# A change to a kernel

A Trainium2 kernel in raw Bass for eight cores. Each change is traced through the code before it is run; then its result is given, and at the end why.

## The inputs

From the reference program:

~~~python
kernel_name = 'mk_sandwich_d1_jaxref_2048_1ad3da'
def setup_inputs(seed: int = 0):
    np.random.seed(seed)
    _w = jnp.asarray
    def _L0_attn_setup():
        import jax, jax.numpy as jnp
        import numpy as np
        HIDDEN_DIM = 2048
        NUM_HEADS = 16
        HEAD_DIM = HIDDEN_DIM // NUM_HEADS
        key = jax.random.key(seed)
        ks = jax.random.split(key, 5)
        B, S, D = (1, 2048, HIDDEN_DIM)
        scale = 1.0 / np.sqrt(D)
        return {'x': jax.random.normal(ks[0], (B, S, D), dtype=jnp.float32), 'w_q': jax.random.normal(ks[1], (D, D), dtype=jnp.float32) * scale, 'w_k': jax.random.normal(ks[2], (D, D), dtype=jnp.float32) * scale, 'w_v': jax.random.normal(ks[3], (D, D), dtype=jnp.float32) * scale, 'w_o': jax.random.normal(ks[4], (D, D), dtype=jnp.float32) * scale}
    _L0_attn_in = _L0_attn_setup()
    def _L0_ffn_setup():
        import jax, jax.numpy as jnp
        import numpy as np
        DIM_IN = 2048
        DIM_HIDDEN = 8192
        key = jax.random.key(seed)
        k_x, k_g, k_u, k_d = jax.random.split(key, 4)
        s_in = 1.0 / np.sqrt(DIM_IN)
        s_hid = 1.0 / np.sqrt(DIM_HIDDEN)
        x = jax.random.normal(k_x, (4, 2048, DIM_IN), dtype=jnp.float32)
        w_gate = jax.random.uniform(k_g, (DIM_HIDDEN, DIM_IN), jnp.float32, -s_in, s_in)
        w_up = jax.random.uniform(k_u, (DIM_HIDDEN, DIM_IN), jnp.float32, -s_in, s_in)
        w_down = jax.random.uniform(k_d, (DIM_IN, DIM_HIDDEN), jnp.float32, -s_hid, s_hid)
        return {'x': x, 'w_gate': w_gate, 'w_up': w_up, 'w_down': w_down}
    _L0_ffn_in = _L0_ffn_setup()
    _d = {
        "L0_attn_x": _L0_attn_in["x"],
        "L0_attn_w_q": _L0_attn_in["w_q"],
        "L0_attn_w_k": _L0_attn_in["w_k"],
        "L0_attn_w_v": _L0_attn_in["w_v"],
        "L0_attn_w_o": _L0_attn_in["w_o"],
        "L0_ffn_w_gate": _L0_ffn_in["w_gate"],
        "L0_ffn_w_up": _L0_ffn_in["w_up"],
        "L0_ffn_w_down": _L0_ffn_in["w_down"],
    }
    _x0 = _d["L0_attn_x"]
    _d["L0_attn_x"] = jax.random.normal(jax.random.fold_in(jax.random.key(seed), 1), (4, 2048, 2048), dtype=_x0.dtype)
    del _x0
    return _d
~~~

## The kernel

This version passes the check below.

~~~python
import contextlib
import numpy as np
import concourse.bass as bass
import concourse.mybir as mybir
from concourse.bass_utils import run_bass_kernel_spmd
F32 = mybir.dt.float32
BF16 = mybir.dt.bfloat16
U8 = mybir.dt.uint8
AF = mybir.ActivationFunctionType
ALU = mybir.AluOpType
D = 2048
S = 2048
NQ = 1024
H = 16
NKC = 16
NTC = 16
NQC = 8
NHC = 64
EPS = 1e-5
QK = float(np.float32(1.0) / np.float32(np.sqrt(128.0)))
SH = 3.0
LN1T_O = 0
VT_O = 65536
OT_O = 131072
W_O = 163840
R_O = W_O + 12288
C_O = R_O + 34816
class Ctr:
    __slots__ = ("s", "n")
    def __init__(self, s):
        self.s = s
        self.n = 0
class Buf:
    __slots__ = ("h", "wid")
    def __init__(self, h, wid):
        self.h = h
        self.wid = wid
    def __call__(self, off, *dims):
        return bass.AP(self.h, off, [[self.wid, 128]] + [list(d) for d in dims])
    def r(self, off, n):
        return bass.AP(self.h, off, [[self.wid, 128], [1, n]])
def build_nc():
    nc = bass.Bass("TRN2", target_bir_lowering=False)
    xb = nc.dram_tensor("xb", [S, D], F32, kind="ExternalInput").ap()
    wq = nc.dram_tensor("wq", [H, 128, D], F32, kind="ExternalInput").ap()
    wk = nc.dram_tensor("wk", [H, 128, D], F32, kind="ExternalInput").ap()
    wv = nc.dram_tensor("wv", [4, 4, 128, D], F32, kind="ExternalInput").ap()
    wo = nc.dram_tensor("wo", [NKC, 128, D], F32, kind="ExternalInput").ap()
    wg = nc.dram_tensor("wg", [NHC, 128, D], F32, kind="ExternalInput").ap()
    wu = nc.dram_tensor("wu", [NHC, 128, D], F32, kind="ExternalInput").ap()
    wd = nc.dram_tensor("wd", [4, 16, 128, D], F32, kind="ExternalInput").ap()
    idn = nc.dram_tensor("idn", [128, 128], F32, kind="ExternalInput").ap()
    x2s = nc.dram_tensor("x2s", [NQ, D], F32).ap()
    out = nc.dram_tensor("out", [NQ, D], F32, kind="ExternalOutput").ap()
    es = contextlib.ExitStack()
    def at(name, off, wid, dt):
        with contextlib.ExitStack() as st:
            if off:
                st.enter_context(nc.sbuf_tensor("pad_" + name, [128, off], U8))
            h = st.enter_context(nc.sbuf_tensor(name, [128, wid], dt))
        return Buf(h, wid)
    PS = Buf(es.enter_context(nc.psum_tensor("ps", [128, 4096], F32)), 4096)
    LN1T = at("ln1t", LN1T_O, 32768, BF16)
    VT = at("vt", VT_O, 32768, BF16)
    OT = at("ot", OT_O, 16384, BF16)
    XS = [at("xs%d" % i, o, 2048, F32) for i, o in enumerate(
        (OT_O, OT_O + 8192, OT_O + 16384, VT_O + 49152, VT_O + 57344))]
    XN = at("xn", OT_O + 24576, 4096, BF16)
    W = at("w", W_O, 6144, BF16)
    WV = at("wvs", R_O, 16384, BF16)
    KT = at("kt", R_O, 4096, BF16)
    QT = at("qt", R_O + 8192, 2048, BF16)
    PT = at("pt", R_O + 12288, 5120, BF16)
    TA = at("ta", R_O + 22528, 1024, BF16)
    TB = at("tb", R_O + 24576, 1024, BF16)
    RB = at("rb", R_O + 26624, 1024, BF16)
    REC = at("rec", R_O + 28672, 512, F32)
    PVC = at("pvc", R_O + 30720, 1024, F32)
    TC0 = at("tc0", OT_O + 30720, 1024, BF16)
    IDENT = at("ident", C_O, 128, BF16)
    ONES = at("ones", C_O + 256, 128, BF16)
    ST = at("st", C_O + 512, 48, F32)
    MV = at("mv", C_O + 704, 8, F32)
    SDV = at("sdv", C_O + 736, 8, F32)
    FS = at("fs", C_O + 768, 192, F32)
    KON = at("kon", C_O + 1536, 2, F32)
    WO = [at("wo0", VT_O, 8192, BF16), at("wo1", VT_O + 16384, 8192, BF16),
          at("wo2", VT_O + 32768, 8192, BF16)]
    WOL = [at("wo12", W_O + 8192, 2048, BF16), at("wo13", W_O, 2048, BF16),
           at("wo14", LN1T_O + 12288, 2048, BF16), at("wo15", W_O + 4096, 2048, BF16)]
    XR = at("xr", LN1T_O + 16384, 6144, F32)
    XN3 = at("xn3", LN1T_O + 40960, 6144, BF16)
    TT = at("tt", LN1T_O + 53248, 2048, F32)
    LN3T = at("ln3t", R_O, 16384, BF16)
    WE = [at("we%d" % i, W_O + 4096 * i, 2048, BF16) for i in range(3)]
    WE += [at("we%d" % (3 + i), OT_O + 4096 * i, 2048, BF16) for i in range(3)]
    WX = [at("wx%d" % i, LN1T_O + 4096 * i, 2048, BF16) for i in range(3)]
    SIL = at("sil", OT_O + 12288, 2048, F32)
    RING = at("ring", OT_O, 16384, BF16)
    GA = at("ga", VT_O, 32768, BF16)
    GB = at("gb", LN1T_O, 32768, BF16)
    FO = at("fo", R_O, 12288, BF16)
    X2 = [at("x2_0", R_O + 24576, 2048, F32), at("x2_1", W_O, 2048, F32)]
    X2 += [at("x2_%d" % (2 + i), VT_O + 8192 * i, 2048, F32) for i in range(6)]
    def G(hc, off, n):
        return GA.r(1024 * hc + off, n) if hc < 32 else GB.r(1024 * (hc - 32) + off, n)
    def C(name):
        return Ctr(es.enter_context(nc.semaphore(name)))
    ops = {"t": [], "v": [], "s": [], "g": [], "y": []}
    past = {}
    def op(e, f, ctr=None, k=1):
        if ctr is None:
            ops[e].append(f)
            return None
        ctr.n += k
        ops[e].append(lambda eng, f=f, s=ctr.s, k=k: f(eng).then_inc(s, k))
        return ctr, ctr.n
    def wt(e, *toks):
        for tok in toks:
            if tok is None:
                continue
            c, v = tok
            if past.get((e, c), 0) >= v:
                continue
            past[(e, c)] = v
            ops[e].append(lambda eng, s=c.s, v=v: eng.wait_ge(s, v))
    def dma(e, dst, src, ctr):
        return op(e, lambda eng: eng.dma_start(dst, src), ctr, 16)
    def mm(dst, lhsT, rhs, start, stop, ctr=None):
        return op("t", lambda e: e.matmul(dst, lhsT, rhs, start=start, stop=stop), ctr)
    def act(dst, src, fn, ctr, bias=0.0, scale=1.0):
        return op("s", lambda e: e.activation(dst, src, fn, bias=bias, scale=scale), ctr)
    def copy_s(dst, src, ctr):
        return op("s", lambda e: e.activation(dst, src, AF.Copy), ctr)
    def tadd(dst, a, b, ctr):
        def f(e):
            with nc.allow_low_precision("bf16 softmax denominator tree"):
                return e.tensor_tensor(dst, a, b, ALU.add)
        return op("v", f, ctr)
    dI = C("dI")
    vK = C("vK")
    k_ident = dma("g", IDENT.r(0, 128), idn[:, :], dI)
    op("v", lambda e: e.memset(ONES.r(0, 128), 1.0))
    op("v", lambda e: e.memset(KON.r(0, 1), EPS))
    k_const = op("v", lambda e: e.memset(KON.r(1, 1), -SH), vK)
    wt("s", k_const)
    EPSC = KON.r(0, 1)
    NEGSH = KON.r(1, 1)
    dX = [C("dX%d" % i) for i in range(5)]
    dWV = [[C("dWV%d%d" % (i, c)) for c in range(4)] for i in range(2)]
    dW = [C("dW%d" % i) for i in range(3)]
    vB = C("vB")
    vM = C("vM")
    sSD = C("sSD")
    vRS = C("vRS")
    vXN = C("vXN")
    tT = C("tT")
    sT = C("sT")
    tV = C("tV")
    sV = C("sV")
    tG = C("tG")
    x_in, aggr, xnorm, xt_pe, lnt = {}, {}, {}, {}, {}
    bank_free = {b: None for b in range(8)}
    def x_load(tc):
        if tc >= 5:
            wt("y", xnorm[tc - 5])
        x_in[tc] = dma("y", XS[tc % 5].r(0, 2048), xb[tc * 128:(tc + 1) * 128, :], dX[tc % 5])
    def row_aggr(p):
        wt("v", (vB, vB.n))
        return op("v", lambda e: e.bn_aggr(MV.r(p * 2, 2), ST.r(p * 24, 24)), vM)
    def row_rstd(p, tok):
        wt("s", tok)
        sd = act(SDV.r(p * 2, 1), MV.r(p * 2 + 1, 1), AF.Sqrt, sSD, bias=EPSC)
        wt("v", sd)
        rs = op("v", lambda e: e.reciprocal(SDV.r(p * 2 + 1, 1), SDV.r(p * 2, 1)), vRS)
        wt("v", rs)
        return rs
    def x_stats(tc):
        p, xs = tc % 2, XS[tc % 5]
        wt("v", x_in[tc], aggr.get(tc - 2))
        for c in range(4):
            op("v", lambda e, c=c: e.bn_stats(ST.r(p * 24 + c * 6, 6), xs.r(c * 512, 512)), vB)
        aggr[tc] = row_aggr(p)
    def x_norm(tc):
        p, xs = tc % 2, XS[tc % 5]
        row_rstd(p, aggr[tc])
        if tc >= 2:
            wt("v", xt_pe[tc - 2])
        xnorm[tc] = op("v", lambda e: e.tensor_scalar(
            XN.r(p * 2048, 2048), xs.r(0, 2048), MV.r(p * 2, 1), SDV.r(p * 2 + 1, 1),
            ALU.subtract, ALU.mult), vXN)
    def x_transpose(tc):
        if tc == 0:
            wt("t", k_ident)
        wt("t", xnorm[tc])
        for q in range(4):
            wt("t", bank_free[q])
            for i in range(4):
                kc = 4 * q + i
                tok = mm(PS.r(q * 512 + i * 128, 128), XN.r((tc % 2) * 2048 + kc * 128, 128),
                         IDENT.r(0, 128), True, True, tT if i == 3 else None)
            wt("s", tok)
            bank_free[q] = copy_s(LN1T(4 * q * 2048 + tc * 128, (2048, 4), (1, 128)),
                                  PS(q * 512, (128, 4), (1, 128)), sT)
        xt_pe[tc] = tok
        lnt[tc] = bank_free[3]
    wv_in = {}
    def wv_load(g, after=(None, None, None, None)):
        for c in range(4):
            if g >= 2:
                wt("g", v_pe[(NTC - 1, g - 2)])
            wt("g", after[c])
            wv_in[(g, c)] = dma("g", WV.r((g % 2) * 8192 + c * 2048, 2048), wv[g, c, :, :], dWV[g % 2][c])
    v_pe = {}
    v_sb = {}
    v_bank = {}
    def v_part(tc, g, c):
        if c == 0:
            v_bank[(tc, g)] = 4 + len(v_bank) % 4
            wt("t", lnt[tc], bank_free[v_bank[(tc, g)]])
        b = v_bank[(tc, g)]
        wt("t", wv_in[(g, c)])
        for kc in range(4 * c, 4 * c + 4):
            tok = mm(PS.r(b * 512, 512), LN1T.r(kc * 2048 + tc * 128, 128),
                     WV.r((g % 2) * 8192 + kc * 512, 512), kc == 0, kc == NKC - 1,
                     tV if kc == NKC - 1 else None)
        if c == 3:
            v_pe[(tc, g)] = tok
    def v_out(tc, g):
        b = v_bank[(tc, g)]
        wt("s", v_pe[(tc, g)])
        bank_free[b] = v_sb[g] = copy_s(VT.r(g * 8192 + tc * 512, 512), PS.r(b * 512, 512), sV)
    def v_proj(tc, g):
        for c in range(4):
            v_part(tc, g, c)
        v_out(tc, g)
    w_in = {}
    w_done = {}
    def w_load(m):
        wt("g", w_done.get(m - 3))
        src = wq if m % 2 == 0 else wk
        w_in[m] = dma("g", W.r((m % 3) * 2048, 2048), src[m // 2, :, :], dW[m % 3])
    def x_norm_behind(tc):
        if tc < NTC:
            x_stats(tc)
        x_norm(tc - 1)
        if tc + 4 < NTC:
            x_load(tc + 4)
    for tc in range(5):
        x_load(tc)
    wv_load(0)
    x_stats(0)
    for tc in range(4):
        x_norm_behind(tc + 1)
        x_transpose(tc)
        if tc:
            for t in range(tc):
                v_part(t, 0, tc - 1)
            for c in range(tc):
                v_part(tc, 0, c)
    for tc in (4, 5):
        x_norm_behind(tc + 1)
        x_transpose(tc)
        for t in (2 * tc - 8, 2 * tc - 7):
            v_part(t, 0, 3)
            v_out(t, 0)
    x_norm_behind(7)
    for k in range(4, NTC):
        if k + 2 < NTC:
            x_transpose(k + 2)
        v_proj(k, 0)
        if k + 4 <= NTC:
            x_norm_behind(k + 4)
    wv_load(1, [x_in[tc] for tc in (7, 9, 11, 13)])
    wt("g", x_in[NTC - 1])
    for m in range(3):
        w_load(m)
    for g in (1, 2, 3):
        if g >= 2:
            wv_load(g)
        for tc in range(NTC):
            v_proj(tc, g)
    sG = C("sG")
    tS = C("tS")
    sE = C("sE")
    tPV = C("tPV")
    sPV = C("sPV")
    vT = C("vT")
    vR = C("vR")
    tD = C("tD")
    vRec = C("vRec")
    vO = C("vO")
    tO = C("tO")
    dWO = [C("dWO%d" % i) for i in range(7)]
    k_sb, q_sb = {}, {}
    rot = [0]
    def next_bank():
        rot[0] += 1
        return 6 + (rot[0] - 1) % 2
    def proj_group(h, gi):
        b = next_bank()
        m = 2 * h if gi < 2 else 2 * h + 1
        t0 = 512 * gi if gi < 2 else 512 * (gi - 2)
        for kc in range(NKC):
            if kc == 0:
                wt("t", bank_free[b], w_in[m])
            last = kc == NKC - 1
            tok = mm(PS.r(b * 512, 512), W.r((m % 3) * 2048 + kc * 128, 128),
                     LN1T.r(kc * 2048 + t0, 512), kc == 0, last, tG if last else None)
            if last:
                w_done[m] = tok
                wt("s", tok)
                if gi < 2:
                    dst = QT.r((h % 2) * 1024 + t0, 512)
                else:
                    dst = KT.r((h % 2) * 2048 + t0, 512)
                bank_free[b] = copy_s(dst, PS.r(b * 512, 512), sG)
                if gi < 2:
                    q_sb[(h, gi)] = bank_free[b]
                else:
                    k_sb[(h, gi - 2)] = bank_free[b]
            yield
    exp_tok, pv_tok, tree_tok, sum_tok, pvc_tok, o_tok = {}, {}, {}, {}, {}, {}
    def scores(h, i):
        pr = i % 2
        if i == 0:
            wt("t", q_sb[(h, 0)], q_sb[(h, 1)])
            wt("t", bank_free[0], bank_free[1])
        if i == 1:
            wt("t", bank_free[2], bank_free[3])
        if i % 4 == 0:
            wt("t", k_sb[(h, i // 4)])
        n = 16 * h + i
        if n >= 2:
            wt("t", exp_tok[n - 2])
        for hf in range(2):
            tok = mm(PS.r(pr * 1024 + hf * 512, 512), KT.r((h % 2) * 2048 + i * 128, 128),
                     QT.r((h % 2) * 1024 + hf * 512, 512), True, True, tS if hf else None)
        wt("s", tok)
        if n >= 5:
            wt("s", pv_tok[n - 5], tree_tok[(n - 5) // 2])
        exp_tok[n] = act(PT.r((n % 5) * 1024, 1024), PS.r(pr * 1024, 1024), AF.Exp, sE,
                         bias=NEGSH, scale=QK)
        bank_free[2 * pr] = bank_free[2 * pr + 1] = exp_tok[n]
    def pv(h, i):
        n = 16 * h + i
        if i == 0:
            wt("t", v_sb[h // 4], bank_free[4], bank_free[5])
        wt("t", exp_tok[n])
        for hf in range(2):
            tok = mm(PS.r((4 + hf) * 512, 512), VT.r((h // 4) * 8192 + i * 512 + (h % 4) * 128, 128),
                     PT.r((n % 5) * 1024 + hf * 512, 512), i == 0, i == 15, tPV if hf else None)
        pv_tok[n] = tok
        if i == 15:
            wt("s", tok)
            if h >= 1:
                wt("s", o_tok[(h - 1, 1)])
            pvc_tok[h] = copy_s(PVC.r(0, 1024), PS.r(2048, 1024), sPV)
            bank_free[4] = bank_free[5] = pvc_tok[h]
    def tree(h, i):
        n = 16 * h + i
        r = i // 4
        dst = TA if i % 4 == 1 else TB
        wt("v", exp_tok[n], (vT, vT.n), (vR, vR.n))
        tree_tok[n // 2] = tadd(dst.r(0, 1024), PT.r(((n - 1) % 5) * 1024, 1024),
                                PT.r((n % 5) * 1024, 1024), vT)
        if i % 4 != 3:
            return
        wt("v", tree_tok[n // 2])
        part = tadd((TC0 if r == 0 else TA).r(0, 1024), TA.r(0, 1024), TB.r(0, 1024), vT)
        if r == 0:
            return
        wt("v", part)
        if r == 1 and h >= 1:
            wt("v", den_tok[(h - 1, 1)])
        sum_tok[h] = tadd(RB.r(0, 1024), (TC0 if r == 1 else RB).r(0, 1024), TA.r(0, 1024), vR)
    den_tok = {}
    def denominators(h, hf, b):
        wt("t", sum_tok[h], bank_free[b])
        den_tok[(h, hf)] = tok = mm(PS.r(b * 512, 512), ONES.r(0, 128), RB.r(hf * 512, 512), True, True, tD)
        wt("v", tok, (vO, vO.n))
        bank_free[b] = rec = op("v", lambda e: e.reciprocal(REC.r(0, 512), PS.r(b * 512, 512)), vRec)
        wt("v", rec, pvc_tok[h])
        o_tok[(h, hf)] = op("v", lambda e: e.tensor_tensor(
            OT.r(h * 1024 + hf * 512, 512), PVC.r(hf * 512, 512), REC.r(0, 512), ALU.mult), vO)
    wo_in = {}
    def wo_load(c, tok):
        wt("g", tok)
        wo_in[c] = dma("g", WO[c](0, (2048, 4), (1, 2048)),
                       bass.AP(wo.tensor, c * 4 * 128 * D, [[D, 128], [128 * D, 4], [1, D]]), dWO[c])
    def wo_last(kc, tok):
        wt("g", tok)
        wo_in[kc] = dma("g", WOL[kc - 12].r(0, 2048), wo[kc, :, :], dWO[kc - 9])
    def wo_at(kc, j):
        return WO[kc // 4].r((kc % 4) * 2048 + j * 512, 512) if kc < 12 else WOL[kc - 12].r(j * 512, 512)
    o_pe = {}
    def o_bank(n):
        if n in (6, 7):
            return n - 6
        return [6, 7, 2, 3, 4, 5][(n if n < 6 else n - 8) % 6]
    def oproj(n, kc):
        qc, j = n // 4, n % 4
        b = o_bank(n)
        if kc == 0:
            wt("t", bank_free[b])
        wt("t", wo_in[kc // 4 if kc < 12 else kc], o_tok[(kc, 0 if qc < 4 else 1)])
        tok = mm(PS.r(b * 512, 512), OT.r(kc * 1024 + qc * 128, 128),
                 wo_at(kc, j), kc == 0, kc == NKC - 1,
                 tO if kc == NKC - 1 else None)
        if kc == NKC - 1:
            o_pe[n] = tok
    for gi in range(4):
        for _ in proj_group(0, gi):
            pass
    w_load(3)
    def fill_of(h):
        for hh, gi in ((h, 4), (h, 5), (h + 1, 0), (h + 1, 1), (h + 1, 2), (h + 1, 3)):
            if hh == H:
                break
            yield from proj_group(hh, gi)
            if gi == 5 and h + 2 < H:
                w_load(2 * h + 4)
            if gi == 1 and h + 2 < H:
                w_load(2 * h + 5)
            if gi == 5 and h == H - 2:
                wo_last(12, w_done[2 * h + 1])
            if gi == 1 and h == H - 2:
                wo_last(13, w_done[2 * h + 2])
            if gi == 5 and h == H - 1:
                wo_last(14, w_done[2 * h + 1])
                wo_last(15, w_done[2 * h + 1])
        if h == H - 1:
            for n in (0, 1):
                for kc in range(14):
                    oproj(n, kc)
                    yield
    FILL = [6, 5, 5, 6, 5, 5, 8, 8, 6, 5, 5, 6, 5, 5, 8, 8]
    LASTFILL = [6, 5, 5, 6, 5, 5, 3, 3, 3, 3, 3, 3, 3, 3, 2, 2]
    for h in range(H):
        fills = FILL if h < H - 1 else LASTFILL
        fill = fill_of(h)
        for i in range(16):
            scores(h, i)
            if h >= 1 and i in (3, 6):
                denominators(h - 1, 0 if i == 3 else 1, next_bank())
            for _ in range(fills[i]):
                next(fill, None)
            if i >= 2:
                pv(h, i - 2)
            elif h >= 1:
                pv(h - 1, 14 + i)
            if i % 2:
                tree(h, i)
            if i == 1 and h in (4, 8, 12):
                wo_load(h // 4 - 1, pv_tok[16 * h - 1])
        next(fill, None)
    oproj(0, 14)
    pv(H - 1, 14)
    oproj(1, 14)
    pv(H - 1, 15)
    for n in (2, 3):
        for kc in range(15):
            oproj(n, kc)
        denominators(H - 1, n - 2, n - 2)
    for kc in range(15):
        oproj(4, kc)
    dXR = [C("dXR%d" % i) for i in range(3)]
    dXS = [C("dXS%d" % i) for i in range(3)]
    vP = C("vP")
    sTT = C("sTT")
    vAd = C("vAd")
    vN3 = C("vN3")
    tT3 = C("tT3")
    sT3 = C("sT3")
    dWE = [C("dWE%d" % i) for i in range(9)]
    xr_in, x2_st, n3_tok, t3_pe, add_tok = {}, {}, {}, {}, {}
    ln3 = {}
    def xr_load(qc):
        sl = qc % 3
        if qc >= 3:
            wt("y", x2_st[qc - 3], n3_tok[qc - 3])
        else:
            wt("y", w_done[2 * H - 1])
        xr_in[qc] = dma("y", XR.r(sl * 2048, 2048), xb[qc * 128:(qc + 1) * 128, :], dXR[sl])
    def o_stats(n):
        b = o_bank(n)
        wt("v", o_pe[n])
        op("v", lambda e: e.bn_stats(ST.r((n % 4) * 6, 6), PS.r(b * 512, 512)), vB)
    def o_chain(qc):
        sl, p = qc % 3, qc % 2
        rs = row_rstd(0, row_aggr(0))
        nm = op("v", lambda e: e.tensor_scalar(MV.r(4, 1), MV.r(0, 1), SDV.r(1, 1), -1.0, ALU.mult, ALU.mult), vP)
        wt("s", nm)
        tt = {}
        for j in ((2, 3, 0, 1) if qc == 1 else range(4)):
            n = 4 * qc + j
            wt("s", add_tok.get((qc - 1, j)))
            b = o_bank(n)
            tt[j] = act(TT.r(j * 512, 512), PS.r(b * 512, 512), AF.Identity, sTT,
                          bias=MV.r(4, 1), scale=SDV.r(1, 1))
            bank_free[b] = tt[j]
        wt("v", xr_in[qc])
        def add(j):
            wt("v", tt[j])
            o = sl * 2048 + j * 512
            add_tok[(qc, j)] = op("v", lambda e: e.tensor_tensor(
                XR.r(o, 512), XR.r(o, 512), TT.r(j * 512, 512), ALU.add), vAd)
        def stats(j):
            wt("v", add_tok[(qc, j)])
            op("v", lambda e: e.bn_stats(ST.r(24 + j * 6, 6), XR.r(sl * 2048 + j * 512, 512)), vB)
        add(0)
        add(1)
        stats(0)
        add(2)
        stats(1)
        add(3)
        stats(2)
        stats(3)
        wt("y", add_tok[(qc, 3)])
        x2_st[qc] = dma("y", x2s[qc * 128:(qc + 1) * 128, :], XR.r(sl * 2048, 2048), dXS[sl])
    def o_norm(qc):
        sl = qc % 3
        row_rstd(1, row_aggr(1))
        if qc >= 3:
            wt("v", t3_pe[qc - 3])
        n3_tok[qc] = op("v", lambda e: e.tensor_scalar(
            XN3.r(sl * 2048, 2048), XR.r(sl * 2048, 2048), MV.r(2, 1), SDV.r(3, 1),
            ALU.subtract, ALU.mult), vN3)
        if qc + 3 < NQC:
            xr_load(qc + 3)
    def t3(qc, q):
        b = q % 2
        wt("t", n3_tok[qc], bank_free[b])
        for i in range(4):
            kc = 4 * q + i
            tok = mm(PS.r(b * 512 + i * 128, 128), XN3.r((qc % 3) * 2048 + kc * 128, 128),
                     IDENT.r(0, 128), True, True, tT3 if i == 3 else None)
        t3_pe[qc] = tok
        wt("s", tok)
        bank_free[b] = copy_s(LN3T(4 * q * 1024 + qc * 128, (1024, 4), (1, 128)),
                              PS(b * 512, (128, 4), (1, 128)), sT3)
        ln3[qc] = bank_free[b]
    we_in, we_done = {}, {}
    def we_buf(m):
        return WX[m] if m < 3 else WE[m % 6]
    def we_load(m, tok=None):
        wt("g", tok, we_done.get(m - 6) if m >= 9 else None)
        src = wg if m % 2 == 0 else wu
        we_in[m] = dma("g", we_buf(m).r(0, 2048), src[m // 2, :, :], dWE[m if m < 3 else 3 + m % 6])
    for qc in range(3):
        xr_load(qc)
    for m in range(3):
        we_load(m, w_done[2 * H - 1])
    for n in range(5):
        oproj(n, 15)
        o_stats(n)
        if n == 3:
            o_chain(0)
    t3_at = [(qc, q) for qc in range(NQC) for q in range(4)]
    for n in range(5, 4 * NQC):
        qc, j = n // 4, n % 4
        if n >= 10:
            t3(*t3_at.pop(0))
        for kc in range(NKC):
            oproj(n, kc)
        o_stats(n)
        if j == 1:
            o_norm(qc - 1)
        if j == 3:
            o_chain(qc)
    o_norm(NQC - 1)
    for m in range(3, 9):
        we_load(m, o_pe[4 * NQC - 1])
    tE = C("tE")
    sS = C("sS")
    vG = C("vG")
    e_n = [0]
    sil_free = {}
    e_pe = [None]
    def eproj(hc, kind, hf, banks):
        m = 2 * hc + kind
        b = banks[e_n[0] % len(banks)]
        e_n[0] += 1
        wt("t", we_in[m], bank_free[b], ln3[4 * hf + 3])
        for kc in range(NKC):
            last = kc == NKC - 1
            tok = mm(PS.r(b * 512, 512), we_buf(m).r(kc * 128, 128),
                     LN3T.r(kc * 1024 + hf * 512, 512), kc == 0, last, tE if last else None)
        we_done[m] = e_pe[0] = tok
        return b, tok
    def gated(hc, hf, gb, ub):
        sl = (2 * hc + hf) % 4
        wt("s", gb[1], sil_free.get(sl))
        bank_free[gb[0]] = sil = act(SIL.r(sl * 512, 512), PS.r(gb[0] * 512, 512), AF.Silu, sS)
        wt("v", ub[1], sil)
        bank_free[ub[0]] = sil_free[sl] = op("v", lambda e: e.tensor_tensor(
            G(hc, hf * 512, 512), SIL.r(sl * 512, 512), PS.r(ub[0] * 512, 512), ALU.mult), vG)
        return sil_free[sl]
    B6 = [6, 7, 2, 3, 4, 5]
    B8 = [0, 1, 2, 3, 4, 5, 6, 7]
    for hf in range(2):
        for hc in range(4):
            if hf == 0 and hc:
                t3(*t3_at.pop(0))
            gb = eproj(hc, 0, hf, B6)
            if hf == 0 and t3_at:
                t3(*t3_at.pop(0))
            ub = eproj(hc, 1, hf, B6)
            if hf == 0 and t3_at and hc < 3:
                t3(*t3_at.pop(0))
            gated(hc, hf, gb, ub)
    for m in range(9, 14):
        we_load(m)
    e_n[0] = 0
    for hc in range(4, NHC):
        if hc == 32:
            for qc in range(NQC):
                wt("v", x2_st[qc])
        gbs = [eproj(hc, 0, hf, B8) for hf in range(2)]
        ubs = [eproj(hc, 1, hf, B8) for hf in range(2)]
        for hf in range(2):
            g_tok = gated(hc, hf, gbs[hf], ubs[hf])
        for m in (2 * hc + 6, 2 * hc + 7):
            if m < 2 * NHC:
                we_load(m)
    dRG = [C("dRG%d" % i) for i in range(8)]
    dX2s = [C("dY%d" % i) for i in range(NQC)]
    dO = [C("dO%d" % i) for i in range(NQC)]
    tF = C("tF")
    tFq = C("tFq")
    sF = C("sF")
    vF = C("vF")
    sX = C("sX")
    vY = C("vY")
    SLOT = [5, 6, 7, 0, 1, 2, 3, 4]
    ring_in, ring_done = {}, {}
    def ring_load(n):
        if n < 3:
            wt("g", o_pe[4 * NQC - 1])
        elif n < 8:
            wt("g", e_pe[0], g_tok)
        else:
            wt("g", ring_done[n - 8])
        ring_in[n] = dma("g", RING.r(SLOT[n % 8] * 2048, 2048), wd[n // 16, n % 16, :, :], dRG[n % 8])
    def x2_load(qc, tok):
        wt("y", tok, x2_st[qc])
        return dma("y", X2[qc].r(0, 2048), x2s[qc * 128:(qc + 1) * 128, :], dX2s[qc])
    for n in range(8):
        ring_load(n)
    x2_in = {0: x2_load(0, e_pe[0]), 1: x2_load(1, e_pe[0])}
    def fmm(j, n, i, qc, ctr=None):
        hc = 4 * (n % 16) + i
        return mm(PS.r(qc * 512, 512), G(hc, qc * 128, 128), RING.r(SLOT[n % 8] * 2048 + i * 512, 512),
                  hc == 0, hc == NHC - 1, ctr)
    late = [b for pair in (gbs, ubs) for b, _ in pair]
    early = [b for b in range(8) if b not in late] + late
    for j in range(4):
        X = 2 if j < 3 else 7
        for q in range(16 - X):
            n = 16 * j + q
            wt("t", ring_in[n])
            for i in range(4):
                for qc in (early if j == q == i == 0 else range(NQC)):
                    if q == 0 and i == 0:
                        wt("t", bank_free[qc])
                    tok = fmm(j, n, i, qc, tFq if (i == 3 and qc == NQC - 1) else None)
            ring_done[n] = tok
            if n + 8 < 64:
                ring_load(n + 8)
            if j == 3 and q == 8:
                wt("y", ring_in[63])
                for qc in range(2, NQC):
                    x2_in[qc] = x2_load(qc, ring_done[16 * j + 5])
        if j == 0:
            wt("t", g_tok)
        for q in range(16 - X, 16):
            wt("t", ring_in[16 * j + q])
        for qc in range(NQC):
            for q in range(16 - X, 16):
                n = 16 * j + q
                for i in range(4):
                    end = q == 15 and i == 3
                    tok = fmm(j, n, i, qc, tF if end else (tFq if qc == NQC - 1 and i == 3 else None))
                if qc == NQC - 1:
                    ring_done[n] = tok
            done = tok
            wt("v", done)
            st = op("v", lambda e, qc=qc, j=j: e.bn_stats(FS.r(qc * 24 + j * 6, 6), PS.r(qc * 512, 512)), vB)
            if j < 3:
                wt("s", st)
                bank_free[qc] = copy_s(FO.r(qc * 1536 + j * 512, 512), PS.r(qc * 512, 512), sF)
                continue
            p = qc % 2
            wt("v", st)
            ag = op("v", lambda e, qc=qc, p=p: e.bn_aggr(MV.r(p * 2, 2), FS.r(qc * 24, 24)), vM)
            row_rstd(p, ag)
            nm = op("v", lambda e, p=p: e.tensor_scalar(
                MV.r(4 + p, 1), MV.r(p * 2, 1), SDV.r(p * 2 + 1, 1), -1.0, ALU.mult, ALU.mult), vP)
            wt("s", nm, x2_in[qc])
            hi = act(X2[qc].r(1024, 1024), X2[qc].r(1024, 1024), AF.Identity, sX, bias=MV.r(4 + p, 1))
            wt("v", (sF, sF.n), x2_in[qc])
            def scaled(o, w, src, p=p, qc=qc):
                return op("v", lambda e: e.scalar_tensor_tensor(
                    X2[qc].r(o, w), src, SDV.r(p * 2 + 1, 1), X2[qc].r(o, w), ALU.mult, ALU.add), vY)
            lo = scaled(0, 1024, FO.r(qc * 1536, 1024))
            wt("s", lo)
            lo = act(X2[qc].r(0, 1024), X2[qc].r(0, 1024), AF.Identity, sX, bias=MV.r(4 + p, 1))
            wt("v", hi)
            scaled(1024, 512, FO.r(qc * 1536 + 1024, 512))
            hi = scaled(1536, 512, PS.r(qc * 512, 512))
            for o, tok in ((0, lo), (1024, hi)):
                wt("y", tok)
                dma("y", out[qc * 128:(qc + 1) * 128, o:o + 1024], X2[qc].r(o, 1024), dO[qc])
        if j < 3:
            for n in (16 * j + 14, 16 * j + 15):
                ring_load(n + 8)
    for qc in range(NQC):
        wt("y", (dO[qc], 32))
    with nc.Block() as block:
        @block.tensor
        def _(eng):
            for f in ops["t"]:
                f(eng)
        @block.vector
        def _(eng):
            for f in ops["v"]:
                f(eng)
        @block.scalar
        def _(eng):
            for f in ops["s"]:
                f(eng)
        @block.gpsimd
        def _(eng):
            for f in ops["g"]:
                f(eng)
        @block.sync
        def _(eng):
            for f in ops["y"]:
                f(eng)
    es.close()
    return nc
_NC_CACHE = [None]
def _layouts(w_q, w_k, w_v, w_o, w_gate, w_up, w_down):
    def rows(wm, n):
        return np.ascontiguousarray(wm.reshape(n, 128, NKC, 128).transpose(0, 3, 2, 1)).reshape(n, 128, D)
    wv_t = np.ascontiguousarray(
        w_v.reshape(4, 512, 4, 4, 128).transpose(0, 2, 4, 3, 1)).reshape(4, 4, 128, D)
    wo_t = np.ascontiguousarray(w_o.reshape(D, NKC, 128).transpose(1, 2, 0))
    wd_t = np.ascontiguousarray(
        w_down.reshape(4, 512, 16, 4, 128).transpose(0, 2, 4, 3, 1)).reshape(4, 16, 128, D)
    return rows(w_q, H), rows(w_k, H), wv_t, wo_t, rows(w_gate, NHC), rows(w_up, NHC), wd_t
def kernel(L0_attn_x, L0_attn_w_q, L0_attn_w_k, L0_attn_w_v, L0_attn_w_o,
           L0_ffn_w_gate, L0_ffn_w_up, L0_ffn_w_down):
    x = np.asarray(L0_attn_x, dtype=np.float32)
    wq_t, wk_t, wv_t, wo_t, wg_t, wu_t, wd_t = _layouts(
        np.asarray(L0_attn_w_q, np.float32), np.asarray(L0_attn_w_k, np.float32),
        np.asarray(L0_attn_w_v, np.float32), np.asarray(L0_attn_w_o, np.float32),
        np.asarray(L0_ffn_w_gate, np.float32), np.asarray(L0_ffn_w_up, np.float32),
        np.asarray(L0_ffn_w_down, np.float32))
    if _NC_CACHE[0] is None:
        _NC_CACHE[0] = build_nc()
    nc = _NC_CACHE[0]
    shared = {"wq": wq_t, "wk": wk_t, "wv": wv_t, "wo": wo_t, "wg": wg_t, "wu": wu_t, "wd": wd_t,
              "idn": np.eye(128, dtype=np.float32)}
    in_maps = []
    for core in range(8):
        b, half = core // 2, core % 2
        own = x[b, half * NQ:(half + 1) * NQ, :]
        oth = x[b, (1 - half) * NQ:(2 - half) * NQ, :]
        m = dict(shared)
        m["xb"] = np.ascontiguousarray(np.concatenate([own, oth], axis=0))
        in_maps.append(m)
    res = run_bass_kernel_spmd(nc, in_maps, core_ids=list(range(8)))
    full = np.empty((4, S, D), np.float32)
    for core in range(8):
        b, half = core // 2, core % 2
        full[b, half * NQ:(half + 1) * NQ, :] = res.results[core]["out"]
    return full
~~~

## The check

Each version is built for the chip and then run in the instruction-level simulator with its race detector on. The run must end, and the outputs must be finite and agree with the reference within bounds. A version can fail by a data race, a semaphore race, a deadlock, NaN or inf, wrong values, a read of memory that it has not written, or a refusal by the build. The simulator fills memory that was never written with NaN and refuses most reads of bytes that still belong to an earlier tile.

## Change 1, to the kernel above

~~~diff
--- before.py
+++ after.py
@@ -83,7 +83,7 @@
     MV = at("mv", C_O + 704, 8, F32)
     SDV = at("sdv", C_O + 736, 8, F32)
     FS = at("fs", C_O + 768, 192, F32)
-    KON = at("kon", C_O + 1536, 2, F32)
+    KON = at("kon", C_O + 1536, 3, F32)
     WO = [at("wo0", VT_O, 8192, BF16), at("wo1", VT_O + 16384, 8192, BF16),
           at("wo2", VT_O + 32768, 8192, BF16)]
     WOL = [at("wo12", W_O + 8192, 2048, BF16), at("wo13", W_O, 2048, BF16),
@@ -145,6 +145,7 @@
     k_const = op("v", lambda e: e.memset(KON.r(1, 1), -SH), vK)
     wt("s", k_const)
     EPSC = KON.r(0, 1)
+    op("s", lambda e: e.activation(KON.r(2, 1), EPSC, AF.Sqrt))
     NEGSH = KON.r(1, 1)
     dX = [C("dX%d" % i) for i in range(5)]
     dWV = [[C("dWV%d%d" % (i, c)) for c in range(4)] for i in range(2)]
@@ -248,7 +249,7 @@
             x_load(tc + 4)
     for tc in range(5):
         x_load(tc)
-    wv_load(0)
+    wv_load(0, [x_in[tc] for tc in range(4)])
     x_stats(0)
     for tc in range(4):
         x_norm_behind(tc + 1)
@@ -268,9 +269,9 @@
     for k in range(4, NTC):
         if k + 2 < NTC:
             x_transpose(k + 2)
-        v_proj(k, 0)
         if k + 4 <= NTC:
             x_norm_behind(k + 4)
+        v_proj(k, 0)
     wv_load(1, [x_in[tc] for tc in (7, 9, 11, 13)])
     wt("g", x_in[NTC - 1])
     for m in range(3):
@@ -559,7 +560,7 @@
     t3_at = [(qc, q) for qc in range(NQC) for q in range(4)]
     for n in range(5, 4 * NQC):
         qc, j = n // 4, n % 4
-        if n >= 10:
+        if n >= 11:
             t3(*t3_at.pop(0))
         for kc in range(NKC):
             oproj(n, kc)
@@ -568,7 +569,6 @@
             o_norm(qc - 1)
         if j == 3:
             o_chain(qc)
-    o_norm(NQC - 1)
     for m in range(3, 9):
         we_load(m, o_pe[4 * NQC - 1])
     tE = C("tE")
@@ -600,7 +600,7 @@
     B8 = [0, 1, 2, 3, 4, 5, 6, 7]
     for hf in range(2):
         for hc in range(4):
-            if hf == 0 and hc:
+            if hf == 0:
                 t3(*t3_at.pop(0))
             gb = eproj(hc, 0, hf, B6)
             if hf == 0 and t3_at:
@@ -608,6 +608,8 @@
             ub = eproj(hc, 1, hf, B6)
             if hf == 0 and t3_at and hc < 3:
                 t3(*t3_at.pop(0))
+            if hf == 0 and hc == 0:
+                o_norm(NQC - 1)
             gated(hc, hf, gb, ub)
     for m in range(9, 14):
         we_load(m)
~~~

### Trace

1. The hunks, in order:
   - `KON` grows from 2 to 3 fp32 columns.
   - A Scalar `Sqrt` reads `KON[0]` and writes `KON[2]`, with no increment.
   - `wv_load(0, ...)` makes the gpsimd queue wait on `x_in[0..3]` (`dX0..dX3`).
   - `v_proj(k, 0)` moves behind `x_norm_behind(k + 4)`.
   - The first interleaved `t3` moves from n=10 to n=11 (banks 0/1, `XN3`, `LN3T`).
   - `o_norm(7)` moves from before `we_load(3..8)` into hf=0, hc=0, before `gated`.
   - hc=0 gains one `t3` pop.

2. `KON` bytes. R_O = 163840+12288 = 176128; C_O = 210944; `KON` starts at 212480 and ends at 212492. The usable space is about 208 KiB, about 212,800 bytes. `FS` ends at C_O+768+768 = C_O+1536, exactly where `KON` starts. No overlap.

3. The added activation. Is `KON[0]` written before it? The Vector queue runs memset `ONES`, memset `KON[0]`, then memset `KON[1]` with vK+1. Scalar waits `vK>=1` just before. The Trainium skill calls the Vector queue strict FIFO, and the increment fires on completion of the last memset, so the earlier memset is done as well. Operands are [128,1] fp32 in SBUF, legal for ScalarE. sqrt(1e-5) is finite. `KON[2]` has no reader and no other writer, so the missing increment leaves nothing unordered. The bias is left to its default; the value used by the builder for it is not printed, though `copy_s` omits it too and `act` passes 0.0 elsewhere. A small residue remains there.

4. `wv_load(0)`. `x_load(0..4)` is emitted earlier on sync and waits for nothing, so dX0..dX3 each reach 16. Could another increment meet these waits? The second on dX0 is `x_load(5)`, behind `wt("y", xnorm[0])`; `xnorm[0]` follows Vector's wait on `x_in[0]`, so all 16 of the first DMA have landed. The same holds for tc=1..3 through `xnorm[1..3]`. Gpsimd had only the ident load before it, so no cycle arises.

5. Moving `v_proj`. At k=4: `x_transpose(6)` uses `xnorm[6]` from `x_norm_behind(7)`; then `x_norm_behind(8)` does stats(8), norm(7), load(12); then `v_proj(4,0)`. Norm(7) waits `xt_pe[5]`, already emitted. At k=8: norm(11) waits `xt_pe[9]`; at k=12: norm(15) waits `xt_pe[13]`, with transpose 14 emitted. k=13..15 have no norm.
   Does Scalar deadlock with sqrt(k+3) ahead of the V copy? Sqrt needs `aggr[k+3]`, issued by Vector in the previous trip; none of its predecessors needs V copy k. Every token is taken only after its instruction is emitted, so emission order stays a valid order for all queues.
   Vector's own order is unchanged, so `ST`, `MV`, `SDV` and `XN` reuse keeps its waits. The V copy for g=0 writes VT bytes 0..16383; `XS[3]`, `XS[4]` begin at 49152. No overlap.

6. Count of `t3` pops: n=11..31 gives 21, leaving 11 of 32. hc=0 pops 3, hc=1 pops 3, hc=2 pops 3, hc=3 pops 2 because of `hc < 3`. Sum 11: no empty pop and none left over.

7. Tokens for `t3`. Block qc starts at n=11+4qc; `o_norm(qc)` is emitted at n=4qc+5. The first, n=11, waits banks 0/1, freed by `o_chain(1)` at n=7. Does `XN3` reuse still see the last reader? `o_norm(qc)` runs at 4qc+5, and `t3(qc-3,3)` at 4qc+2, so `t3_pe[qc-3]` is the q=3 token. For qc=6: `t3(3,3)` at n=26, norm at n=29. For qc=7: `t3(4,3)` is index 19, n=30.

8. The late `o_norm(7)`. Remaining pops begin at index 21: hc=0 takes (5,1),(5,2),(5,3); then `o_norm(7)`; hc=1 takes (6,0..2); hc=2 takes (6,3),(7,0),(7,1); hc=3 takes (7,2),(7,3). `n3_tok[7]` exists before (7,0). It writes slot 1, last read by (4,3); blocks 5 and 6 use slots 2 and 0.
   Are its statistics intact? Between `o_chain(7)` and it no Vector operation is emitted, and `row_aggr(1)` waits the full `vB.n`. `XR` slot 1 is untouched: only its outgoing DMA reads it, and no `xr_load(10)` exists.

9. FFN first trips. `eproj` hf=0 waits `ln3[3]`, whose q=3 copy is emitted at n=26. hf=1 waits `ln3[7]` after all 11 pops. `t3` uses banks 0/1 while B6 uses 6,7,2,3,4,5, all released by `o_chain(6)` and `o_chain(7)`. `gated(0,0)` writes GA in VT, disjoint from `XR` and `XN3`. GB and the later WE loads into reused slots come after hc=4; the first GB write, at hc=32, follows the `x2_st` waits and `gated` behind `ln3[7]`.

10. Weighing. No fault was found. The riskiest new access is the late write of `XN3` slot 1 by `o_norm(7)`; `wt("v", t3_pe[qc - 3])` closes it with the final token of block 4. Next is the early Scalar read of `KON[0]`, closed by `wt("s", k_const)`. The forecast is a pass, with slight doubt over the default bias.

Verdict before the run: it passes the check (chance of passing: 92 in 100).

### Result

The version passed the check. It also gave the right result on a Trainium2 chip.

## Why change 1 passed

A near version read memory that it had not written, or went out of bounds:

~~~text
RuntimeError: Attempt to read data for sbuf tensor ln3t (id: 80) accessed memory that's potentially conflicting with
  - tb (line 60, 
~~~

From that version to this one:

~~~diff
--- before.py
+++ after.py
@@ -601,5 +601,5 @@
     for hf in range(2):
         for hc in range(4):
-            if hf == 0 and hc < 3:
+            if hf == 0:
                 t3(*t3_at.pop(0))
             gb = eproj(hc, 0, hf, B6)
~~~

The change delays the first interleaved `t3` to `if n >= 11:`, so only 21 of the 32 entries of `t3_at` are popped in the projection loop and 11 remain. The FFN prologue must pop exactly 11 before any hf=1 `eproj`.

With `if hf == 0:` it pops 3+3+3+2 = 11. In the near version the first pop is missing at hc=3, giving 3+3+3+1 = 10. Block (7,3) is never transposed, yet `ln3[7]` still holds the token of (7,2), so the wait `ln3[4 * hf + 3]` is met. The hf=1 matmul at kc=12 then reads token columns 896..1023 of `LN3T`, bytes from R_O+24576+1792 = R_O+26368. That lies inside `TB` (R_O+24576 to R_O+26624), which matches the message naming `ln3t` and `tb`.

The deciding rule comes from the code: every block must be popped before its reader, because a token in `ln3` does not count blocks. The refusal of stale bytes comes from the check.

The late `o_norm(NQC - 1)` is emitted before the first block-7 pop, which falls in hc=2, and `wt("v", t3_pe[qc - 3])` protects `XN3` slot 1.

The trace in hindsight. Step 6 decided it: 21 pops, 11 left, and 3+3+3+2 in the prologue, the count that the near version misses by one. Step 8 adds that `n3_tok[7]` exists before (7,0), and step 9 that hf=1 follows all pops. One clause of step 9 is false: it puts the later WE loads into reused slots after hc=4, but `for m in range(9, 14): we_load(m)` is emitted before the hc=4 loop. It does no harm, because each of these loads waits on `we_done.get(m - 6)` and the `WE` slots are disjoint from `XR`, `XN3` and `LN3T`. The other steps hold. Step 3 left the default bias of the added activation open; the build and the run accepted it. Step 3 also leans on FIFO order plus the last memset's completion for the earlier memset; the page it cites gives queue order, and the clean runs are consistent with that without proving it.

To carry over. When a software-pipelined work list is started later, recount the pops over all loops and require the total before the first full reader. A dictionary token overwritten per block does not show that the last block was issued.
